# A change to a kernel

A Trainium2 kernel in Tile for eight cores. Each change is traced through the code before it is run; then its result is given, and at the end why.

## The inputs

From the reference program:

~~~python
kernel_name = 'mk_adj_preln_d1_adj_r2_1bcdfb'
_drawn_inputs = setup_float32
def setup_float32(seed: int=0):
    np.random.seed(seed)
    _w = jnp.asarray
    def _rec_inputs():
        import jax
        import jax.numpy as jnp
        _gk = jax.random.key(0)
        x = 7.22e-05 + 1 * jax.random.normal(jax.random.fold_in(_gk, 1), (64, 128, 1024), jnp.float32)
        _a = jax.random.bernoulli(jax.random.fold_in(_gk, 2), 0.015625, (128, 128))
        _a = jnp.logical_or(_a, jnp.swapaxes(_a, -1, -2))
        _a = jnp.logical_or(_a, jnp.eye(128, dtype=bool))
        _af = _a.astype(jnp.float32)
        _af = _af * jax.random.uniform(jax.random.fold_in(_gk, 3), (128, 128), jnp.float32, 0.05, 0.27663)
        adj = _af
        return (x, adj)
    x, adj = _rec_inputs()
    def _L0_gnn_setup():
        import jax, jax.numpy as jnp
        import numpy as np
        N, B, T = (1024, 16, 128)
        key = jax.random.key(0)
        k1, k2, k3, k4 = jax.random.split(key, 4)
        x = jax.random.normal(k1, (B, T, N), dtype=jnp.float32)
        weight = jax.random.normal(k2, (T, T), dtype=jnp.float32) * (1.0 / np.sqrt(T))
        bias = jax.random.normal(k3, (T,), dtype=jnp.float32) * 0.01
        u = jax.random.uniform(k4, (N * N, 2), dtype=jnp.float32, minval=1e-06, maxval=1.0 - 1e-06)
        gumbel = -jnp.log(-jnp.log(u))
        return {'x': x, 'weight': weight, 'bias': bias, 'gumbel': gumbel}
    _L0_gnn_all = _L0_gnn_setup()
    _L0_gnn_in = {k: v for k, v in _L0_gnn_all.items() if k in ('bias', 'gumbel')}
    del _L0_gnn_all
    return {'x': x, 'adj': adj, 'L0_gnn_bias': _L0_gnn_in['bias'], 'L0_gnn_gumbel': _L0_gnn_in['gumbel']}
def setup_float32(seed=0):
    import zlib
    import numpy as np
    out = dict(_drawn_inputs(seed))
    spreads = {}
    factors = {'L0_gnn_bias': 6.086, 'L0_gnn_gumbel': 8.0}
    for name, (base, spread) in spreads.items():
        noise = np.random.default_rng([zlib.crc32(name.encode()), seed]).standard_normal(out[name].shape)
        drawn = base * np.exp(spread * noise) if base else spread * noise
        out[name] = jnp.asarray(drawn.astype(out[name].dtype))
    for name, factor in factors.items():
        out[name] = (out[name] * factor).astype(out[name].dtype)
    return out
def setup_inputs():
    return {k: jnp.asarray(v).astype(jnp.bfloat16) for k, v in setup_float32(0).items()}
~~~

## The kernel

This version passes the check below.

~~~python
import numpy as np
from concourse import mybir, bass
from concourse.libnrt import PhysicalAddress, get_dma_mask_from_physical, logical_to_physical_core_id
F32 = mybir.dt.float32
BF = mybir.dt.bfloat16
OP = mybir.AluOpType
AF = mybir.ActivationFunctionType
GROUPS = [list(range(8))]
BIG = 3.0e38
KEEP = 8
def input_shard_spec():
    return {"x": (("core_a", "core_b", "hbm"), None, None)}
def routes(arm):
    me = arm.logical % 8
    base = arm.logical - me
    phys = [logical_to_physical_core_id(base + r, arm.node_id_4, trn_type="TRN2") for r in range(8)]
    mask = get_dma_mask_from_physical(phys[me], phys[0])
    return me, PhysicalAddress.from_phys(phys[0], node_id=arm.node_id_4), mask
def kernel(tc, ins, outs):
    nc = tc.nc
    x, w, bias, gum = ins["x"], ins["adj"], ins["L0_gnn_bias"], ins["L0_gnn_gumbel"]
    out = outs[0]
    V, S, G, T = nc.vector, nc.scalar, nc.gpsimd, nc.tensor
    idtab = nc.inline_tensor(np.eye(128, dtype=np.float32))
    pid = nc.partition_id()
    NP = 4
    PW = 1024 // NP
    pcs = [slice(PW * i, PW * i + PW) for i in range(NP)]
    with tc.sbuf_pool(name="sb", bufs=1) as P:
        X = P.tile([128, 8, 1024], BF, name="X")
        RECV = P.tile([128, 7, 8, 1024], BF, name="RECV")
        XW = P.tile([128, 8, 8, 128], BF, name="XW")
        WALL = P.tile([128, 8, 1024], BF, name="WALL")
        XR = P.tile([128, 8, 128], BF, name="XR")
        XNALL = P.tile([128, 8, 128], BF, name="XNALL")
        DB = P.tile([128, 8, 128], BF, name="DB")
        NMALL = RECV[:, 2, :, :]
        H = RECV[:, 6, :, :]
        def scratch(slot, kb, n, dt):
            v = RECV[:, slot - 1, :, :].rearrange("p u n -> p (u n)")[:, 512 * kb:512 * kb + n * (2 if dt is F32 else 1)]
            return v.bitcast(dt) if dt is not BF else v
        early = tc.psum_pool(name="ps", bufs=4)
        PP = early.__enter__()
        n_ps = [0]
        def ps():
            n_ps[0] += 1
            return PP.tile([128, 1024], F32, name=f"ps{n_ps[0]}", tag="ps")
        Q0, Q1, H1 = slice(0, 256), slice(256, 512), slice(512, 1024)
        chunks = [(Q0, 0, 1), (Q0, 1, 2), (Q0, 2, 4), (Q0, 4, 6), (Q0, 6, 8), (Q1, 0, 2), (Q1, 2, 4), (Q1, 4, 6), (Q1, 6, 8)]
        chunks += [(H1, u, u + 1) for u in range(8)]
        with tc.manual_schedule(), tc.collective(replica_groups=GROUPS, shared_outs=[t[:] for t in (RECV, WALL, XR, XNALL, DB)], sems=3 + NP + 3 + 2 * len(chunks)) as cc:
            s_xr, s_xn, s_d = cc.sems[:3]
            s_n, s_w, s_out = cc.sems[3:3 + NP], cc.sems[3 + NP:6 + NP], cc.sems[6 + NP:]
            wsb = P.tile([128, 128], BF, name="wsb")
            idf = P.tile([128, 128], F32, name="idf")
            bsb = P.tile([128, 1], BF, name="bsb")
            grow = scratch(6, 0, 2048, BF).rearrange("p (j two) -> p j two", two=2)
            gcol = scratch(6, 4, 2048, BF).rearrange("p (c j two) -> p c j two", c=8, two=2)
            g3 = gum[:, :].rearrange("(i j) two -> i j two", j=1024)
            for b in range(8):
                nc.sync.dma_start(out=X[:, b, :], in_=x[b, :, :])
                if b == 1:
                    nc.sync.dma_start(out=idf[:], in_=idtab[:, :])
                    nc.sync.dma_start(out=wsb[:], in_=w[:, :])
            nc.sync.dma_start(out=gcol, in_=g3[:, bass.ds(pid * 128, 128), :].rearrange("(c p) j two -> p c j two", p=128))
            nc.sync.dma_start(out=grow, in_=g3[bass.ds(pid * 128, 128), :, :])
            nc.sync.dma_start(out=bsb[:], in_=bias[:].rearrange("(p a) -> p a", a=1))
            onesb = P.tile([128, 128], BF, name="onesb")
            epst = P.tile([128, 1], F32, name="epst")
            EW = P.tile([128, 256], BF, name="EW")
            negI = P.tile([128, 128], F32, name="negI")
            bsf = P.tile([128, 1], F32, name="bsf")
            idb = EW[:, 0:128]
            EW32 = P.tile([128, 256], BF, name="EW32")
            mhalf = P.tile([128, 1], F32, name="mhalf")
            warm = P.tile([128, 1], F32, name="warm")
            G.memset(epst[:], 1e-5)
            G.memset(mhalf[:], -0.5)
            G.memset(onesb[:], 1.0)
            S.activation(warm[:], epst[:], AF.Sqrt)
            G.tensor_copy(out=EW[:, 0:128], in_=idf[:])
            G.tensor_copy(out=EW[:, 128:256], in_=wsb[:])
            G.tensor_scalar(EW32[:], EW[:], 32.0, None, OP.mult)
            stat = P.tile([128, 8, 8], F32, name="stat")
            bst = P.tile([128, 2, 6], F32, name="bst")
            scr = scratch(4, 8, 1024, BF)
            sc2 = scratch(4, 10, 1024, BF)
            EWB = scratch(4, 4, 2048, BF).rearrange("p (b n) -> p b n", b=8)
            xs_ps = ps()
            st = lambda b, k: stat[:, b, k:k + 1]
            DT_TILES = (6, 7)
            def stats(b):
                if b in DT_TILES:
                    V.bn_stats(out=bst[:, 0, :], in_=X[:, b, 0:512])
                    V.bn_stats(out=bst[:, 1, :], in_=X[:, b, 512:1024])
                else:
                    V.tensor_scalar(scr, X[:, b, :], 1.0, 0.0, OP.mult, OP.add, accum_out=st(b, 0))
            def stats2(b):
                if b in DT_TILES:
                    V.bn_aggr(out=stat[:, b, 5:7], in_=bst[:])
                    S.activation(st(b, 3), st(b, 6), AF.Sqrt, bias=epst[:], scale=1.0)
                    V.tensor_scalar(st(b, 1), st(b, 5), -1.0, None, OP.mult)
                else:
                    V.tensor_scalar(st(b, 1), st(b, 0), -1.0 / 1024, None, OP.mult)
                    S.activation(sc2, X[:, b, :], AF.Square, bias=st(b, 1), scale=1.0, accum_out=st(b, 2))
                    G.tensor_scalar(st(b, 3), st(b, 2), 1024e-5, None, OP.add)
                    G.tensor_tensor(st(b, 4), st(b, 3), mhalf[:], OP.pow)
                    G.tensor_scalar(EWB[:, b, :], EW32[:], st(b, 4), None, OP.mult)
            def relu(b):
                V.tensor_scalar(H[:, b, :], X[:, b, :], st(b, 1), 0.0, OP.add, OP.max)
            def norm(b):
                if b in DT_TILES:
                    V.reciprocal(st(b, 4), st(b, 3))
                    V.tensor_scalar(EWB[:, b, :], EW[:], st(b, 4), None, OP.mult)
                for h in range(2):
                    T.matmul(xs_ps[:, 512 * h:512 * h + 512], lhsT=EWB[:, b, 0:128], rhs=H[:, b, 512 * h:512 * h + 512], start=(b == 0), stop=(b == 7))
            def xw_mm(b):
                xw_ps = ps()
                for c in range(8):
                    T.matmul(xw_ps[:, 128 * c:128 * c + 128], lhsT=H[:, b, 128 * c:128 * c + 128], rhs=EWB[:, b, 128:256], start=True, stop=True)
                return xw_ps
            def xw_evac(b, xw_ps, eng="S"):
                o, i = XW[:, :, b, :], xw_ps[:].rearrange("p (c o) -> p c o", c=8)
                if eng == "S":
                    S.activation(o, i, AF.Copy)
                else:
                    V.tensor_copy(out=o, in_=i)
            xws = {}
            for b in range(8):
                stats(b)
                if b == 6:
                    S.activation(H[:, 5, :], X[:, 5, :], AF.Relu, bias=st(5, 1), scale=1.0)
                elif b >= 1:
                    relu(b - 1)
                stats2(b)
                if b >= 2:
                    norm(b - 2)
                if b in (4, 5, 6):
                    xws[b - 4] = xw_mm(b - 4)
            relu(7)
            norm(6)
            norm(7)
            xp = P.tile([128, 1024], BF, name="xp")
            V.tensor_copy(out=xp[:, 0:512], in_=xs_ps[:, 0:512])
            S.activation(xp[:, 512:1024], xs_ps[:, 512:1024], AF.Copy)
            inc = cc.remote_dma_broadcast_einops(XR[:], xp[:].rearrange("p (s f) -> p s f", s=8), remote_sem=s_xr, rearrange="R p S f -> S p R f")
            cc.wait_inc(s_xr, inc, acquire=[XR[:]])
            Dcol = scratch(5, 0, 1024, F32).rearrange("p (c s) -> p c s", c=8)
            Drow = scratch(5, 8, 1024, F32)
            M = scratch(5, 12, 1024, F32)
            DT = scratch(4, 0, 1024, F32)
            G.tensor_tensor(Drow, grow[:, :, 1], grow[:, :, 0], OP.subtract)
            V.tensor_tensor(Dcol, gcol[:, :, :, 1], gcol[:, :, :, 0], OP.subtract)
            xw_evac(0, xws[0])
            xw_evac(1, xws[1])
            xa_ps = ps()
            xaT = xa_ps[:, 0:128]
            for r in range(8):
                T.matmul(xaT, lhsT=XR[:, r, :], rhs=idb, start=(r == 0), stop=(r == 7))
            dt_ps = ps()
            for c in range(8):
                T.transpose(dt_ps[:, 128 * c:128 * c + 128], Dcol[:, c, :], idf[:])
            sq = P.tile([128, 128], BF, name="sq")
            XAT = P.tile([128, 128], BF, name="XAT")
            DG = P.tile([128, 128], BF, name="DG")
            nr = P.tile([128, 4], F32, name="nr")
            S.activation(sq[:], xaT, AF.Square, accum_out=nr[:, 0:1])
            V.tensor_copy(out=XAT[:], in_=xaT)
            S.activation(nr[:, 1:2], nr[:, 0:1], AF.Sqrt)
            V.tensor_scalar(nr[:, 2:3], nr[:, 1:2], 64e-12, None, OP.max)
            V.reciprocal(nr[:, 3:4], nr[:, 2:3])
            V.tensor_scalar(DG[:], idb, nr[:, 3:4], None, OP.mult)
            xnp = xa_ps[:, 512:640]
            T.matmul(xnp, lhsT=XAT[:], rhs=DG[:], start=True, stop=True)
            xn = P.tile([128, 128], BF, name="xn")
            V.tensor_copy(out=xn[:], in_=xnp)
            inc = cc.remote_dma_broadcast_einops(XNALL[:], xn[:], remote_sem=s_xn, repeat="R p f -> S p R f")
            cc.wait_inc(s_xn, inc, acquire=[XNALL[:]])
            G.tensor_scalar(negI[:], idf[:], -BIG, None, OP.mult)
            xw_evac(2, xws[2])
            V.tensor_tensor(M, Drow, dt_ps[:], OP.min)
            S.activation(DT, dt_ps[:], AF.Copy)
            V.tensor_tensor(M[:, bass.ds(pid * 128, 128)], M[:, bass.ds(pid * 128, 128)], negI[:], OP.add)
            xws[3] = xw_mm(3)
            cos = ps()
            nm = P.tile([128, 1024], BF, name="nm")
            cnt = P.tile([128, NP + 2], F32, name="cnt")
            for h in range(2):
                T.matmul(cos[:, 512 * h:512 * h + 512], lhsT=xn[:], rhs=XNALL[:, 4 * h:4 * h + 4, :], start=True, stop=True)
            for i, sl in enumerate(pcs):
                V.scalar_tensor_tensor(nm[:, sl], cos[:, sl], 1.0, M[:, sl], OP.mult, OP.is_gt, accum_out=cnt[:, i:i + 1])
                inc = cc.remote_dma_broadcast_einops(NMALL[:, :, sl], nm[:, sl], remote_sem=s_n[i], repeat="R p f -> S p R f")
                cc.wait_inc(s_n[i], inc, acquire=[NMALL[:, :, sl]])
            nmT = P.tile([128, 8, 128], BF, name="nmT")
            tp = ps()
            tpb = tp[:, 0:512].bitcast(BF)
            for c in range(8):
                T.transpose(tpb[:, 128 * c:128 * c + 128], nm[:, 128 * c:128 * c + 128], idb)
            S.activation(nmT[:].rearrange("p c s -> p (c s)"), tpb, AF.Copy)
            xw_evac(3, xws[3])
            xws[4] = xw_mm(4)
            xw_evac(4, xws[4])
            A = P.tile([128, 1024], BF, name="A")
            AT = P.tile([128, 1024], BF, name="AT")
            NE = P.tile([128, 128], BF, name="NE")
            V.tensor_tensor(AT[:], cos[:], DT, OP.is_gt)
            V.tensor_tensor(A[:], cos[:], Drow, OP.is_gt)
            V.reduce_sum(out=cnt[:, NP:NP + 1], in_=cnt[:, 0:NP], axis=mybir.AxisListType.X)
            V.tensor_scalar(cnt[:, NP + 1:NP + 2], cnt[:, NP:NP + 1], 1.5, -1.0, OP.is_lt, OP.mult)
            V.tensor_scalar(NE[:], idb, cnt[:, NP + 1:NP + 2], 1.0, OP.mult, OP.add)
            for t in (AT, A):
                V.tensor_tensor(t[:, bass.ds(pid * 128, 128)], t[:, bass.ds(pid * 128, 128)], NE[:], OP.mult)
            C2 = P.tile([128, 1024], BF, name="C2")
            W = P.tile([128, 1024], BF, name="W")
            WT = P.tile([128, 1024], BF, name="WT")
            deg = P.tile([128, NP], F32, name="deg")
            xws[5] = xw_mm(5)
            c_ps = [ps(), ps()]
            for i, sl in enumerate(pcs):
                cp = c_ps[i // 2][:, 512 * (i % 2):512 * (i % 2) + PW]
                for c in range(8):
                    T.matmul(cp, lhsT=nmT[:, c, :], rhs=NMALL[:, c, sl], start=(c == 0), stop=(c == 7))
                S.activation(C2[:, sl], cp, AF.Square)
                V.scalar_tensor_tensor(WT[:, sl], C2[:, sl], 1.0, AT[:, sl], OP.mult, OP.mult, accum_out=deg[:, i:i + 1])
                if i < NP - 1:
                    V.tensor_tensor(W[:, sl], C2[:, sl], A[:, sl], OP.mult)
                if i < 2:
                    xw_evac(5 + i, xws[5 + i])
                    xws[6 + i] = xw_mm(6 + i)
            dg = P.tile([128, 6], F32, name="dg")
            V.reduce_sum(out=dg[:, 0:1], in_=deg[:], axis=mybir.AxisListType.X)
            V.tensor_scalar(dg[:, 1:2], dg[:, 0:1], 1.0, None, OP.max)
            S.activation(dg[:, 2:3], dg[:, 1:2], AF.Sqrt)
            V.tensor_tensor(W[:, pcs[-1]], C2[:, pcs[-1]], A[:, pcs[-1]], OP.mult)
            V.tensor_scalar(dg[:, 3:4], dg[:, 0:1], 0.0, None, OP.is_gt)
            V.reciprocal(dg[:, 4:5], dg[:, 2:3])
            V.tensor_scalar(dg[:, 5:6], dg[:, 4:5], dg[:, 3:4], None, OP.mult)
            WS = P.tile([128, 1024], BF, name="WS")
            RD = P.tile([128, 128], BF, name="RD")
            dbo = P.tile([128, 128], BF, name="dbo")
            db_ps = ps()
            for k in range(KEEP):
                T.matmul(db_ps[:, 512:1024], lhsT=onesb[:], rhs=XNALL[:, 0:4, :], start=True, stop=True)
            wsl = [Q0, Q1, H1]
            def send_w(i):
                inc = cc.remote_dma_broadcast_einops(WALL[:, :, wsl[i]], WS[:, wsl[i]], remote_sem=s_w[i], repeat="R p f -> S p R f")
                cc.wait_inc(s_w[i], inc, acquire=[WALL[:, :, wsl[i]]])
            V.tensor_scalar(WS[:, Q0], W[:, Q0], dg[:, 5:6], None, OP.mult)
            send_w(0)
            V.tensor_scalar(RD[:], idb, dg[:, 5:6], None, OP.mult)
            T.matmul(db_ps[:, 0:128], lhsT=onesb[:], rhs=RD[:], start=True, stop=True)
            S.activation(dbo[:], db_ps[:, 0:128], AF.Copy)
            incd = cc.remote_dma_broadcast_einops(DB[:], dbo[:], remote_sem=s_d, repeat="R p f -> S p R f")
            cc.wait_inc(s_d, incd, acquire=[DB[:]])
            V.tensor_scalar(WS[:, Q1], W[:, Q1], dg[:, 5:6], None, OP.mult)
            V.tensor_scalar(WS[:, H1], W[:, H1], dg[:, 5:6], None, OP.mult)
            send_w(1)
            S.activation(bsf[:], bsb[:], AF.Copy)
            xw_evac(7, xws[7])
            for k in range(KEEP):
                T.matmul(db_ps[:, 512:1024], lhsT=onesb[:], rhs=XNALL[:, 0:4, :], start=True, stop=True)
            early.__exit__(None, None, None)
            DBf = DB[:].rearrange("p r f -> p (r f)")
            late = tc.psum_pool(name="mps", bufs=8)
            MP = late.__enter__()
            def compute(i):
                sl, ua, ub = chunks[i]
                n = sl.stop - sl.start
                for u in range(ua, ub):
                    mp = MP.tile([128, 512], F32, name=f"mp{u}_{sl.start}", tag="mp")
                    for c in range(8):
                        T.matmul(mp[:, 0:n], lhsT=XW[:, c, u, :], rhs=WALL[:, c, sl], start=(c == 0), stop=(c == 7))
                    tmp = P.tile([128, 512], BF, name=f"tmp{u}_{sl.start}", tag="tmp", bufs=4)
                    V.tensor_tensor(tmp[:, 0:n], mp[:, 0:n], DBf[:, sl], OP.mult)
                    V.scalar_tensor_tensor(X[:, u, sl], tmp[:, 0:n], bsf[:], X[:, u, sl], OP.add, OP.add)
            def deliver(ids):
                for arm in tc.SwitchCoreId([mybir.EngineType.Pool], n=512):
                    me, pa, mask = routes(arm)
                    for i in ids:
                        sl, ua, ub = chunks[i]
                        for k in range(2):
                            cs = s_out[2 * i + k]
                            if me == 0:
                                if k == 0:
                                    cc.wait_inc(cs, 48 * (ub - ua), acquire=[RECV[:, 0:3, ua:ub, sl]])
                                else:
                                    cc.wait_inc(cs, 32 * (ub - ua), acquire=[RECV[:, 3:7, ua:ub, sl]])
                            elif (me >= 4) == (k == 1):
                                for u in range(ua, ub):
                                    cc.remote_dma_fused([bass.RemoteDMATransfer(dma_engine_mask=mask, srcs=[X[:, u, sl]], dsts=[bass.Dst(RECV[:, me - 1, u, sl], rid=pa.rid, pnc=pa.pnc, write_sem=cs.sem)])])
            compute(0)
            compute(1)
            deliver([0, 1])
            send_w(2)
            for i in range(2, len(chunks)):
                compute(i)
            deliver(range(2, len(chunks)))
            late.__exit__(None, None, None)
        with tc.If(pid == 0):
            o4 = out[:, :, :].rearrange("(r b) o d -> o r b d", r=8)
            for sl, ua, ub in chunks:
                for u in range(ua, ub):
                    nc.sync.dma_start(out=o4[:, 0, u, sl], in_=X[:, u, sl])
                for ra, rb in ((1, 4), (4, 8)):
                    for u in range(ua, ub):
                        nc.sync.dma_start(out=o4[:, ra:rb, u, sl], in_=RECV[:, ra - 1:rb - 1, u, sl])
~~~

## The check

Each version is built for the chip and then run in the instruction-level simulator with its race detector on. The run must end, and the outputs must be finite and agree with the reference within bounds. A version can fail by a data race, a semaphore race, a deadlock, NaN or inf, wrong values, a read of memory that it has not written, or a refusal by the build. The simulator fills memory that was never written with NaN and refuses most reads of bytes that still belong to an earlier tile. Tile gives a tile its slot at its first write; tiles of one tag take their slots in the order in which the code first writes them, while other ready work may be reordered; a deadlock over slots is found when the kernel is built. The race detector takes semaphore waits and drains, with what follows from them, as order. Queue order serves between TensorE's matmuls and transposes, except in the row-tile case below; on another engine it does not order a compute instruction's write after an earlier compute instruction's read, whatever the distance. It also counts as data races, when nothing orders them, two engines on one PSUM bank and 32-partition quadrant, reads included; two matmuls from different row tiles of one tiling mode into one bank and quadrant; and two Pool instructions in which different Q7 cores both read or both write the same 16 partitions, the cores being counted from each operand's start partition. A wait on an engine's compute instruction covers its earlier compute instructions. Most reads of SBUF or PSUM bytes last written under another tensor's name are refused, padding included.

## Change 1, to the kernel above

~~~diff
--- before.py
+++ after.py
@@ -7,7 +7,6 @@
 AF = mybir.ActivationFunctionType
 GROUPS = [list(range(8))]
 BIG = 3.0e38
-KEEP = 8
 def input_shard_spec():
     return {"x": (("core_a", "core_b", "hbm"), None, None)}
 def routes(arm):
@@ -39,12 +38,14 @@
         def scratch(slot, kb, n, dt):
             v = RECV[:, slot - 1, :, :].rearrange("p u n -> p (u n)")[:, 512 * kb:512 * kb + n * (2 if dt is F32 else 1)]
             return v.bitcast(dt) if dt is not BF else v
-        early = tc.psum_pool(name="ps", bufs=4)
+        early = tc.psum_pool(name="ps", bufs=1)
         PP = early.__enter__()
         n_ps = [0]
+        def bank(tag, w=512, bufs=1):
+            n_ps[0] += 1
+            return PP.tile([128, w], F32, name=f"ps{n_ps[0]}", tag=tag, bufs=bufs)
         def ps():
-            n_ps[0] += 1
-            return PP.tile([128, 1024], F32, name=f"ps{n_ps[0]}", tag="ps")
+            return bank("r", 1024, 2)
         Q0, Q1, H1 = slice(0, 256), slice(256, 512), slice(512, 1024)
         chunks = [(Q0, 0, 1), (Q0, 1, 2), (Q0, 2, 4), (Q0, 4, 6), (Q0, 6, 8), (Q1, 0, 2), (Q1, 2, 4), (Q1, 4, 6), (Q1, 6, 8)]
         chunks += [(H1, u, u + 1) for u in range(8)]
@@ -86,9 +87,9 @@
             scr = scratch(4, 8, 1024, BF)
             sc2 = scratch(4, 10, 1024, BF)
             EWB = scratch(4, 4, 2048, BF).rearrange("p (b n) -> p b n", b=8)
-            xs_ps = ps()
+            xs_ps = [bank("a0"), bank("a1")]
             st = lambda b, k: stat[:, b, k:k + 1]
-            DT_TILES = (6, 7)
+            DT_TILES = (7,)
             def stats(b):
                 if b in DT_TILES:
                     V.bn_stats(out=bst[:, 0, :], in_=X[:, b, 0:512])
@@ -103,17 +104,22 @@
                 else:
                     V.tensor_scalar(st(b, 1), st(b, 0), -1.0 / 1024, None, OP.mult)
                     S.activation(sc2, X[:, b, :], AF.Square, bias=st(b, 1), scale=1.0, accum_out=st(b, 2))
-                    G.tensor_scalar(st(b, 3), st(b, 2), 1024e-5, None, OP.add)
-                    G.tensor_tensor(st(b, 4), st(b, 3), mhalf[:], OP.pow)
-                    G.tensor_scalar(EWB[:, b, :], EW32[:], st(b, 4), None, OP.mult)
+                    if b < 6:
+                        G.tensor_scalar(st(b, 3), st(b, 2), 1024e-5, None, OP.add)
+                        G.tensor_tensor(st(b, 4), st(b, 3), mhalf[:], OP.pow)
+                    else:
+                        S.activation(st(b, 3), st(b, 2), AF.Sqrt, bias=epst[:], scale=1.0 / 1024)
+                    if b == 0:
+                        G.tensor_scalar(EWB[:, b, :], EW32[:], st(b, 4), None, OP.mult)
             def relu(b):
                 V.tensor_scalar(H[:, b, :], X[:, b, :], st(b, 1), 0.0, OP.add, OP.max)
             def norm(b):
-                if b in DT_TILES:
+                if b >= 6:
                     V.reciprocal(st(b, 4), st(b, 3))
-                    V.tensor_scalar(EWB[:, b, :], EW[:], st(b, 4), None, OP.mult)
+                if b > 0:
+                    V.tensor_scalar(EWB[:, b, :], (EW if b >= 6 else EW32)[:], st(b, 4), None, OP.mult)
                 for h in range(2):
-                    T.matmul(xs_ps[:, 512 * h:512 * h + 512], lhsT=EWB[:, b, 0:128], rhs=H[:, b, 512 * h:512 * h + 512], start=(b == 0), stop=(b == 7))
+                    T.matmul(xs_ps[h][:], lhsT=EWB[:, b, 0:128], rhs=H[:, b, 512 * h:512 * h + 512], start=(b == 0), stop=(b == 7))
             def xw_mm(b):
                 xw_ps = ps()
                 for c in range(8):
@@ -128,21 +134,19 @@
             xws = {}
             for b in range(8):
                 stats(b)
-                if b == 6:
-                    S.activation(H[:, 5, :], X[:, 5, :], AF.Relu, bias=st(5, 1), scale=1.0)
-                elif b >= 1:
+                if b >= 1:
                     relu(b - 1)
                 stats2(b)
                 if b >= 2:
                     norm(b - 2)
-                if b in (4, 5, 6):
+                if b in (4, 5):
                     xws[b - 4] = xw_mm(b - 4)
             relu(7)
             norm(6)
             norm(7)
             xp = P.tile([128, 1024], BF, name="xp")
-            V.tensor_copy(out=xp[:, 0:512], in_=xs_ps[:, 0:512])
-            S.activation(xp[:, 512:1024], xs_ps[:, 512:1024], AF.Copy)
+            V.tensor_copy(out=xp[:, 0:512], in_=xs_ps[0][:])
+            S.activation(xp[:, 512:1024], xs_ps[1][:], AF.Copy)
             inc = cc.remote_dma_broadcast_einops(XR[:], xp[:].rearrange("p (s f) -> p s f", s=8), remote_sem=s_xr, rearrange="R p S f -> S p R f")
             cc.wait_inc(s_xr, inc, acquire=[XR[:]])
             Dcol = scratch(5, 0, 1024, F32).rearrange("p (c s) -> p c s", c=8)
@@ -153,7 +157,12 @@
             V.tensor_tensor(Dcol, gcol[:, :, :, 1], gcol[:, :, :, 0], OP.subtract)
             xw_evac(0, xws[0])
             xw_evac(1, xws[1])
-            xa_ps = ps()
+            spare = bank("m2")
+            def keep_warm(n):
+                for k in range(n):
+                    T.matmul(spare[:], lhsT=onesb[:], rhs=xp[:, 0:512], start=True, stop=True)
+            keep_warm(4)
+            xa_ps = bank("m1")
             xaT = xa_ps[:, 0:128]
             for r in range(8):
                 T.matmul(xaT, lhsT=XR[:, r, :], rhs=idb, start=(r == 0), stop=(r == 7))
@@ -170,41 +179,44 @@
             V.tensor_scalar(nr[:, 2:3], nr[:, 1:2], 64e-12, None, OP.max)
             V.reciprocal(nr[:, 3:4], nr[:, 2:3])
             V.tensor_scalar(DG[:], idb, nr[:, 3:4], None, OP.mult)
-            xnp = xa_ps[:, 512:640]
+            xnp = xa_ps[:, 256:384]
             T.matmul(xnp, lhsT=XAT[:], rhs=DG[:], start=True, stop=True)
+            xws[2] = xw_mm(2)
+            keep_warm(4)
             xn = P.tile([128, 128], BF, name="xn")
             V.tensor_copy(out=xn[:], in_=xnp)
             inc = cc.remote_dma_broadcast_einops(XNALL[:], xn[:], remote_sem=s_xn, repeat="R p f -> S p R f")
             cc.wait_inc(s_xn, inc, acquire=[XNALL[:]])
             G.tensor_scalar(negI[:], idf[:], -BIG, None, OP.mult)
-            xw_evac(2, xws[2])
             V.tensor_tensor(M, Drow, dt_ps[:], OP.min)
             S.activation(DT, dt_ps[:], AF.Copy)
+            xw_evac(2, xws[2])
             V.tensor_tensor(M[:, bass.ds(pid * 128, 128)], M[:, bass.ds(pid * 128, 128)], negI[:], OP.add)
-            xws[3] = xw_mm(3)
-            cos = ps()
+            cos = [bank("a0"), bank("a1")]
             nm = P.tile([128, 1024], BF, name="nm")
             cnt = P.tile([128, NP + 2], F32, name="cnt")
             for h in range(2):
-                T.matmul(cos[:, 512 * h:512 * h + 512], lhsT=xn[:], rhs=XNALL[:, 4 * h:4 * h + 4, :], start=True, stop=True)
+                T.matmul(cos[h][:], lhsT=xn[:], rhs=XNALL[:, 4 * h:4 * h + 4, :], start=True, stop=True)
+            xws[3] = xw_mm(3)
+            xw_evac(3, xws[3])
             for i, sl in enumerate(pcs):
-                V.scalar_tensor_tensor(nm[:, sl], cos[:, sl], 1.0, M[:, sl], OP.mult, OP.is_gt, accum_out=cnt[:, i:i + 1])
+                V.scalar_tensor_tensor(nm[:, sl], cos[i // 2][:, PW * (i % 2):PW * (i % 2) + PW], 1.0, M[:, sl], OP.mult, OP.is_gt, accum_out=cnt[:, i:i + 1])
                 inc = cc.remote_dma_broadcast_einops(NMALL[:, :, sl], nm[:, sl], remote_sem=s_n[i], repeat="R p f -> S p R f")
                 cc.wait_inc(s_n[i], inc, acquire=[NMALL[:, :, sl]])
             nmT = P.tile([128, 8, 128], BF, name="nmT")
-            tp = ps()
-            tpb = tp[:, 0:512].bitcast(BF)
+            tp = bank("m1")
+            tpb = tp[:].bitcast(BF)
             for c in range(8):
                 T.transpose(tpb[:, 128 * c:128 * c + 128], nm[:, 128 * c:128 * c + 128], idb)
             S.activation(nmT[:].rearrange("p c s -> p (c s)"), tpb, AF.Copy)
-            xw_evac(3, xws[3])
             xws[4] = xw_mm(4)
             xw_evac(4, xws[4])
             A = P.tile([128, 1024], BF, name="A")
             AT = P.tile([128, 1024], BF, name="AT")
             NE = P.tile([128, 128], BF, name="NE")
-            V.tensor_tensor(AT[:], cos[:], DT, OP.is_gt)
-            V.tensor_tensor(A[:], cos[:], Drow, OP.is_gt)
+            for t, d in ((AT, DT), (A, Drow)):
+                for h in range(2):
+                    V.tensor_tensor(t[:, 512 * h:512 * h + 512], cos[h][:], d[:, 512 * h:512 * h + 512], OP.is_gt)
             V.reduce_sum(out=cnt[:, NP:NP + 1], in_=cnt[:, 0:NP], axis=mybir.AxisListType.X)
             V.tensor_scalar(cnt[:, NP + 1:NP + 2], cnt[:, NP:NP + 1], 1.5, -1.0, OP.is_lt, OP.mult)
             V.tensor_scalar(NE[:], idb, cnt[:, NP + 1:NP + 2], 1.0, OP.mult, OP.add)
@@ -214,19 +226,18 @@
             W = P.tile([128, 1024], BF, name="W")
             WT = P.tile([128, 1024], BF, name="WT")
             deg = P.tile([128, NP], F32, name="deg")
-            xws[5] = xw_mm(5)
-            c_ps = [ps(), ps()]
+            c_ps = [bank("m2"), bank("m1")]
             for i, sl in enumerate(pcs):
-                cp = c_ps[i // 2][:, 512 * (i % 2):512 * (i % 2) + PW]
+                cp = c_ps[i % 2][:, PW * (i // 2):PW * (i // 2) + PW]
                 for c in range(8):
                     T.matmul(cp, lhsT=nmT[:, c, :], rhs=NMALL[:, c, sl], start=(c == 0), stop=(c == 7))
                 S.activation(C2[:, sl], cp, AF.Square)
                 V.scalar_tensor_tensor(WT[:, sl], C2[:, sl], 1.0, AT[:, sl], OP.mult, OP.mult, accum_out=deg[:, i:i + 1])
                 if i < NP - 1:
                     V.tensor_tensor(W[:, sl], C2[:, sl], A[:, sl], OP.mult)
-                if i < 2:
-                    xw_evac(5 + i, xws[5 + i])
-                    xws[6 + i] = xw_mm(6 + i)
+                    xws[5 + i] = xw_mm(5 + i)
+                    if i < 2:
+                        xw_evac(5 + i, xws[5 + i])
             dg = P.tile([128, 6], F32, name="dg")
             V.reduce_sum(out=dg[:, 0:1], in_=deg[:], axis=mybir.AxisListType.X)
             V.tensor_scalar(dg[:, 1:2], dg[:, 0:1], 1.0, None, OP.max)
@@ -238,9 +249,9 @@
             WS = P.tile([128, 1024], BF, name="WS")
             RD = P.tile([128, 128], BF, name="RD")
             dbo = P.tile([128, 128], BF, name="dbo")
-            db_ps = ps()
-            for k in range(KEEP):
-                T.matmul(db_ps[:, 512:1024], lhsT=onesb[:], rhs=XNALL[:, 0:4, :], start=True, stop=True)
+            db_ps = bank("m1")
+            spare = bank("m2")
+            keep_warm(4)
             wsl = [Q0, Q1, H1]
             def send_w(i):
                 inc = cc.remote_dma_broadcast_einops(WALL[:, :, wsl[i]], WS[:, wsl[i]], remote_sem=s_w[i], repeat="R p f -> S p R f")
@@ -257,8 +268,7 @@
             send_w(1)
             S.activation(bsf[:], bsb[:], AF.Copy)
             xw_evac(7, xws[7])
-            for k in range(KEEP):
-                T.matmul(db_ps[:, 512:1024], lhsT=onesb[:], rhs=XNALL[:, 0:4, :], start=True, stop=True)
+            keep_warm(8)
             early.__exit__(None, None, None)
             DBf = DB[:].rearrange("p r f -> p (r f)")
             late = tc.psum_pool(name="mps", bufs=8)
~~~

### Trace

1. The hunks, in order.
   - `KEEP` goes.
   - The early PSUM pool becomes `bufs=1`, with `bank(tag, w, bufs)`. `ps()` is now tag `r`, 1024 wide, 2 bufs.
   - `xs_ps` becomes tiles `a0` and `a1`.
   - `DT_TILES=(7,)`. Tile 6 gets the Square sum and a Sqrt on ScalarE. `EWB` for b=1..5 moves from Pool to VectorE.
   - `H[:,5]` goes from ScalarE to VectorE, and `xw_mm(2)` leaves the first loop.
   - New `spare` (`m2`) with `keep_warm`; `xa_ps` is `m1`, with `xnp` at 256:384.
   - `xw_mm(2)` comes after `xnp`, `cos` is `a0`/`a1`, and `xw_mm(3)` comes after `cos`.
   - `tp` is `m1`, and the `AT`/`A` compares are split in halves.
   - `c_ps` is `m2`/`m1`, alternating by `i % 2`. `xw_mm(5..7)` run inside the loop at i=0,1,2.
   - `db_ps` is `m1`, and a second `spare` is `m2`.

2. PSUM space. The tags take `a0` 1 bank, `a1` 1, `m1` 1, `m2` 1 and `r` 2 × 2 banks. The sum is 8 banks, exactly the 8 × 2 KiB per partition. The `bufs=` argument of a tile call is already used for `tmp`. It fits.

3. Python names. Are any uses of `KEEP` left? Both loops that used it are replaced. `keep_warm` reads `spare` as a closure variable at call time: calls 1 and 2 see the first `m2` tile, and the later calls see the second one, assigned just before `keep_warm(4)`. `for t, d in (...)` rebinds only names that are not used afterwards with the old meaning.

4. Slots of tag `r`, by first write: xw0, xw1, dt, xw2, xw3, xw4, xw5, xw6, xw7.
   - dt takes xw0's slot. `xw_evac(0, ...)` stands before the transposes.
   - xw2 takes xw1's slot after `xw_evac(1, ...)`, also earlier.
   - xw3 takes dt's. Its readers, `V.tensor_tensor(M, Drow, dt_ps[:], OP.min)` and the `DT` copy, stand before `xws[3] = xw_mm(3)`.
   - xw4 needs xw2 evacuated, which is done before `cos`.
   - i=0: xw5 needs xw3, evacuated right after its matmuls. i=1: xw6 needs xw4, evacuated. i=2: xw7 needs xw5, evacuated at i=0.
   - xw7 is read by `xw_evac(7, xws[7])` before the pool exits.
   
   No tile waits for a release written after it.

5. Slots of the one-buffer tags.
   - `a0`/`a1`: `xs_ps` is last read by the two `xp` copies, and `cos` is written later.
   - `m1`: `xa_ps` (last read by the `xn` copy), `tp` (last read by the `nmT` copy), `c_ps[1]` (first write i=1, last read i=3), `db_ps` (first write with `RD`).
   - `m2`: `spare`, last written by the second `keep_warm(4)`; then `c_ps[0]` from i=0, last read i=2; then the second `spare`.
   
   Is there a cycle? Does `dt_ps` in `xw_mm(3)`'s slot chain hold up `cos`? The `cos` matmuls are issued before `xw_mm(3)` and need only `a0`/`a1`, `xn` and `XNALL`. There is no cycle.

6. Groups within a bank. The Trainium skill's PSUM page says a start clears the written bits of the bank on the written quadrants, but not the data.
   - `xa_ps`: the `xaT` group of 8 closes before `xnp` starts at column 256, and `xaT` is not accumulated again.
   - `c_ps`: i=0 fills `m2` 0:256 and i=2 fills `m2` 256:512. Group 0 is closed by then. Likewise i=1 and i=3 on `m1`.
   - `xs_ps`: h=0 and h=1 interleave over b=0..7 but own separate banks.
   
   No open group loses its bits.

7. Bank conflicts. Could TensorE write `m2` for i=2 while ScalarE reads i=0 from the same bank? Both are the same tile, and Tile orders any same-bank pair of two engines within a tensor. The same serves `xnp` against the two readers of `xaT`, and `dt_ps` read by VectorE and ScalarE. `keep_warm` writes only `m2`, on TensorE, and nobody reads it.

8. Tile 6 arithmetic. `stats(6)` accumulates the sum, `st1 = -sum/1024`, and `st2` is the sum of squared deviations. Then `S.activation(st(b, 3), st(b, 2), AF.Sqrt, bias=epst[:], scale=1.0 / 1024)` gives sqrt(var + 1e-5). `norm(6)` takes the reciprocal and multiplies the unscaled `EW`. Tiles 1..5: `st4 = (ss + 1024e-5)^-0.5`, which is 1/32 of the wanted factor, times `EW32`. Tile 0 keeps the Pool form and skips `b > 0`. Tile 7: bn_aggr, Sqrt, reciprocal, `EW`. Every `EWB[:, b, :]` is written exactly once, before `norm`'s matmuls. `relu(5)` at b=6 computes max(x - mean, 0), as the removed activation did.

9. Slices. `cos[i // 2][:, PW * (i % 2):...]` gives columns 0:256 and 256:512 of `a0`, then of `a1`, matching `pcs`. `tp[:].bitcast(BF)` turns 512 fp32 into 1024 bf16, and the eight transposes of 128 fill it. In the `AT`/`A` compares, `d` is sliced 0:512 and 512:1024 beside `cos[h]`. Each VectorE instruction has one PSUM input. The column map of `cp` changes only its place; `C2[:, sl]` still gets piece i.

10. `keep_warm` operands. `onesb` is memset early, and `xp[:, 0:512]` is written by VectorE before the first call and never rewritten. Its remote send only reads it. Initialised and finite.

11. Core 0's `RECV` holds `EWB` (index 3), `M`/`Drow` (index 4), `H` (index 6) and `NMALL` (index 2), and the other cores' `deliver` writes land there. `xw_mm(7)` now reads `H` and `EWB` at i=2 instead of i=1. Can a delivery overtake it? A sender's first chunk needs `WALL` from core 0, hence core 0's `send_w(0)`. That waits for `WS[:, Q0]`, scaled by `dg`, which sums `deg` including i=3. Piece 3 needs `C2` of i=3, hence the i=3 matmuls, issued after `xw_mm(7)` on TensorE. The skill's TensorE page states that matmuls complete in program order, and a wait on an instruction covers the earlier ones. The reads of `DT`, `Drow` and `NMALL` stand before the same point, so this stays ordered.

12. Do later reads of the shared tensors remain? The removed keep loops read `XNALL`, and the new ones read `xp`. That takes a shared read away. Semaphore lists and `wait_inc` amounts are untouched, since `len(chunks)` and `NP` stay.

13. Pool exit. The final `keep_warm(8)` leaves TensorE writes in `m2`. The late `mp` tiles are written by the same engine, in queue order without row tiles, and read only after their own eight matmuls. `xw_evac(7)` is an accessor of its `r` tile, so its release precedes reuse.

14. Weighing. No step left a fault open. The riskiest new access is the read of `H` and `EWB` by `xw_mm(7)` at i=2, against remote deliveries into `RECV`. It is closed by `S.activation(C2[:, sl], cp, AF.Square)` of i=3, through `deg` and `dg` to `send_w(0)`. Next comes the one-buffer slot reuse, closed by the release order of steps 4 and 5. The forecast is that the version passes.

Verdict before the run: it passes the check (chance of passing: 90 in 100).

### Result

The version passed the check.

## Why change 1 passed

A near version failed with a data race:

~~~text
concourse.bass_interp.WorkerRaceCondition: Worker process crashed during simulation: 1 (exit code 1)
Worker 1 raised bass_rust.RaceCondition: Multi-core race on RECV_106: prior op issued by core 0, current op issued by core 7 (detected on core 0)
WRITE(RECV_106) without proper synchronization with prior op READ(RECV_106) which is core 0 PE instruction #312, but this WRITE is only synchronized with core 0 PE instructions through #296.
[cut]
~~~

From that version to this one:

~~~diff
--- before.py
+++ after.py
@@ -161,5 +161,5 @@
             def keep_warm(n):
                 for k in range(n):
-                    T.matmul(spare[:], lhsT=onesb[:], rhs=H[:, 0, 0:512], start=True, stop=True)
+                    T.matmul(spare[:], lhsT=onesb[:], rhs=xp[:, 0:512], start=True, stop=True)
             keep_warm(4)
             xa_ps = bank("m1")
~~~

The place most easily broken is the operand of the new `keep_warm` matmuls. `H = RECV[:, 6, :, :]`, and the arm for `me == 7` delivers to `RECV[:, me - 1, u, sl]`, which is that same slot on core 0.

In the near version `keep_warm` read `H[:, 0, 0:512]`, and it is called again after `c_ps` and after `send_w(1)`. Core 7's delivery is ordered only behind what it has learned from core 0, through core 0's broadcasts that core 7's results depend on. The message shows the limit: PE instruction #312 reads `RECV_106`, while the WRITE is synchronized only through #296. The operand of `keep_warm` is the only line that differs, so #312 is a `keep_warm` matmul, and it is one of the last eight. The late `keep_warm(4)` stands before the `RD` matmul, whose result core 7 needs through `DB`, so those four are covered. After `keep_warm(8)` no TensorE result of core 0 reaches core 7, and nothing reads `spare`.

Here the operand is `xp[:, 0:512]`, private to the core and never a delivery target, so the late matmuls touch no part of `RECV`. The last PE reads of `H` are those of `xw_mm(7)` at i=2. They precede the i=3 matmuls, whose result reaches `send_w(0)` through `C2`, `deg` and `dg`. The Trainium skill's TensorE page states that matmuls complete in program order, and the check's rule says a wait on an engine's compute instruction covers its earlier compute instructions. The deciding rule, from the message: a remote write must be synchronized with every prior local read of its target, on whichever engine.

On a chip. No chip run of this version is shown, and a pass in the simulator leaves that open.

The trace in hindsight. The forecast was right. Step 11 decided it, with step 10 supplying that the keep-warm operand is `xp`. Step 11 followed `xw_mm(7)` through the i=3 piece to `send_w(0)`; the near version's message confirms that a late PE read of `RECV` is what would have raced. Step 12 saw that the old keep loops read `XNALL` and the new ones `xp`, without naming `H` as the dangerous choice. Recounted: 8 banks; nine `r` tiles in two slots; four pieces over `m2` and `m1`. The result settles, for the build, that the slots of steps 4 and 5 do not deadlock and, for the simulator, the bank sharing of step 7.

To carry over. When filler matmuls are added or moved late in a kernel with remote deliveries, check that their operands do not lie in a buffer that peers write, because no peer's send waits for a matmul whose result nobody reads, unless a later matmul on the same core, or something there that waits for or drains the filler, feeds something that the peer's send depends on.
